# A change to a kernel

A Trainium2 kernel in raw Bass. Each change is traced through the code before it is run; then its result is given, and at the end why.

## The inputs

From the reference program:

~~~python
kernel_name = 'mk_xattn_ffn_d1_seqx_r4_fd9c96'
~~~

The reference program's inputs, by name, type and shape:

~~~text
x: float32 [4, 512, 512]
ctx_2048: float32 [4, 512, 512]
mask_BxSx4224_bf0: bool [4, 512, 1056]
L0_xattn_wq: float32 [512, 512]
L0_xattn_wk: float32 [512, 512]
L0_xattn_wv: float32 [512, 512]
L0_xattn_wo: float32 [512, 512]
L0_ffn_gate_w: float32 [64, 512]
L0_ffn_gate_up_proj: float32 [64, 512, 384]
L0_ffn_down_proj: float32 [64, 192, 512]
L0_ffn_shared_gate_w: float32 [384, 512]
L0_ffn_shared_up_w: float32 [384, 512]
L0_ffn_shared_down_w: float32 [512, 384]
~~~

## The kernel

This version passes the check below. Parts that the changes do not touch are left out, as marked.

~~~python
from contextlib import ExitStack
import numpy as np
import concourse.bass as bass
from concourse import mybir
F32 = mybir.dt.float32
F32R = mybir.dt.float32r
BF16 = mybir.dt.bfloat16
I32 = mybir.dt.int32
U32 = mybir.dt.uint32
ALU = mybir.AluOpType
ACT = mybir.ActivationFunctionType
AX = mybir.AxisListType
P = 128
B, S, D = 4, 512, 512
T = B * S
C = D // P
NT = S // P
KV = 2 * S
E, K, CAP = 64, 6, 128
I = 192
SI = 2 * I
EPS = 1e-5
SCALE = float(D) ** -0.5
ROWS = T + CAP
OVER = float(1 << 20)
BANKS = 4
FIRST = [("xnT", i) for i in range(NT)] + [("q", m) for m in range(C)] + [("k", m) for m in range(C)] + [("v", 0)]
def groups_of(more):
    nxt = more * 1
    return (
        [("pT", n) for n in range(6)] + [("v", 1), ("pT", 6), ("pT", 7), ("v", 2), ("v", 3)]
        + [("av", 0), ("av", 1)] + [("xnT", 0), ("xnT", 1)] * nxt + [("av", 2), ("av", 3)]
        + [("xnT", 2), ("xnT", 3)] * nxt + [("wo", i) for i in range(NT)]
        + [("q", 0), ("q", 1)] * nxt + [("x2T", i) for i in range(NT)] + [("q", 2), ("q", 3)] * nxt
        + ([("logitsT", 0), ("k", 0), ("logits", 0), ("k", 1), ("k", 2), ("k", 3), ("v", 0), ("pos", 0), ("pos", 1)]
           if more else [("logits", 0), ("logits", 1), ("pos", 0), ("tab", 0), ("tabw", 0)])
    )
GROUPS = {"first": FIRST, True: groups_of(True), False: groups_of(False)}
PER = len(GROUPS[True])
assert PER % BANKS == 0
AT = {key: {name: n for n, name in enumerate(groups)} for key, groups in GROUPS.items()}
SPLIT = {key: [g for g in groups if g[0] in ("xnT", "q", "k", "v", "pT", "av", "x2T")]
         for key, groups in GROUPS.items()}
SPLIT_AT = {key: {name: n for n, name in enumerate(groups)} for key, groups in SPLIT.items()}
FIRST_ITEMS = ["gate", "wq'", "wk'", "ctxT'", "wv'"]
ITEMS = ["ctx", "wo", "ctxT'", "wq'", "wk'", "wv'"]
LAST_ITEMS = ["ctx", "wo", "sg", "su", "sd"]
WSLOT = {"wq'": 0, "wk'": 1, "wv'": 0, "wo": 1}
def place(b, key, group):
    return AT[key][group] if key == "first" else len(FIRST) + b * PER + AT[key][group]
def split_place(b, key, group):
    if key == "first":
        return SPLIT_AT[key][group]
    return len(SPLIT["first"]) + b * len(SPLIT[True]) + SPLIT_AT[key][group]
def item_index(key, name):
    if key == "first":
        return FIRST_ITEMS.index(name)
    return len(FIRST_ITEMS) + (ITEMS if key else LAST_ITEMS).index(name)
def item_place(b, key, name):
    return item_index(key, name) + (0 if key == "first" else b * len(ITEMS))
def wait_alone(eng, sem, value, passed):
    eng.wait_ge(sem, value)
    eng.sem_inc(passed, 1)
def attention_and_router(nc, ctx, sem, t, table, x2_rows, second_sum, x2T_kept, kept):
    def sb(name, shape, dt=F32):
        return ctx.enter_context(nc.sbuf_tensor(name, shape, dt))
    def pair(name, shape):
        return sb(name + "_hi", shape, F32R), sb(name + "_lo", shape, F32R)
    ident, slot, rows, own = kept.ident, kept.slot, kept.rows, kept.own
    stage = sb("stage", [P, 2, C * D])
    w = pair("w", [P, 2, C * D])
    gate = sb("gate", [P, C, 2, E], F32R)
# ... lines 73 to 91 left out
    before = sb("before", [P, P], BF16)
# ... lines 93 to 116 left out
    earlier = sb("earlier", [P, NT + 1, E], BF16)
# ... lines 118 to 121 left out
    def plain(h):
        return h.bitcast(F32)
    def three(operand):
        return tuple(h[:, 0:3, :] for h in operand)
    kept.sg, kept.su = [tuple(h[:, 0:3, :].rearrange("p c n -> p (c n)") for h in k) for k in (kT, ctxT)]
    kept.sd = three(xnT)
    kept.shidT = tuple(h[:, C:C + 3, :] for h in pT)
    kept.x2T = {0: v, 1: v, 2: x2T, 3: x2T}
# ... lines 130 to 134 left out
    bank = ctx.enter_context(nc.psum_tensor("bank", [P, BANKS, 512], F32))
    scores = ctx.enter_context(nc.psum_tensor("scores", [P, 2, KV], F32))
# ... lines 137 to 174 left out
    kept.idx_ready = sem("idx_ready")
    kept.routed = sem("routed")
    kept.x2T_loaded = [sem("x2T_loaded0"), sem("x2T_loaded1")]
    kept.x2_stored, kept.base_stored, kept.pads_stored = x2_stored, base_stored, pads_stored
    kept.item_low, kept.shared_split = item_low, item_place(B - 1, False, "sd") + 1 + 2
    kept.attended = place(B - 1, False, ("av", C - 1)) + 1
    kept.rows_ready, kept.slots_free = rows_ready, slots_free
    kept.sum_cleared = sem("sum_cleared")
    kept.group_full, kept.projected = group_full, place(B - 1, False, ("wo", NT - 1)) + 1
# ... lines 184 to 189 left out
    def flat(operand):
        return tuple(h[:, :, :].rearrange("p c n -> p (c n)") for h in operand)
    def weight(name):
        return tuple(h[:, WSLOT[name], :].rearrange("p (c n) -> p c n", n=D) for h in w)
    def item_dest(name):
        if name in WSLOT:
            return tuple(h[:, WSLOT[name], :] for h in w)
        if name == "gate":
            return gate[:, :, 0, :], gate[:, :, 1, :]
        if name in ("sg", "su"):
            return kept.sg if name == "sg" else kept.su
        if name == "sd":
            return tuple(h.rearrange("p c n -> p (c n)") for h in kept.sd)
        return flat({"ctxT'": ctxT, "ctx": cx}[name])
    def item_stage(key, name):
        to = stage[:, item_index(key, name) % 2, :]
        if name == "gate":
            return to[:, 0:C * E].rearrange("p (c e) -> p c e", e=E)
        return to[:, 0:3 * D] if name in ("sg", "su", "sd") else to
    def split_dest(group):
        kind, n = group
        if kind in ("xnT", "x2T"):
            return tuple(h[:, :, n * P:(n + 1) * P] for h in (xnT if kind == "xnT" else x2T))
        if kind == "pT":
            i, c = n // 2, (n % 2) * 4
            return tuple(h[:, c:c + 4, i * P:(i + 1) * P] for h in pT)
        to = {"q": qT, "k": kT, "v": v, "av": qT}[kind]
        return tuple(h[:, n:n + 1, :] for h in to)
    def bank_of(key, group):
        return bank[:, (AT[key][group] + (0 if key == "first" else len(FIRST))) % BANKS, :]
    def split_source(key, group):
        inner = P if group[0] in ("xnT", "x2T", "pT") else 512
        return bank_of(key, group).rearrange("p (c n) -> p c n", n=inner)
# ... lines 223 to 285 left out
        def link(ins):
            steps[0] += 1
            ins.then_inc(pool_step, 1)
            pool.wait_ge(pool_step, steps[0])
# ... lines 290 to 313 left out
        def first_norm(n):
            pool.wait_ge(var_ready, n + 1)
            pool.tensor_tensor(rstd[:, :], veps[:, :], half[:, :], ALU.pow).then_inc(rstd_ready, 1)
# ... lines 317 to 345 left out
    def scalar(act, two):
        def high_item(b, key, name):
            n = item_index(key, name)
            loads = n // 2 + 1 if key == "first" else b * (len(ITEMS) // 2) + n // 2 + 1
            act.wait_ge(stage_loaded[n % 2], loads * 16)
            act.activation(item_dest(name)[0], item_stage(key, name), ACT.Copy).then_inc(item_high, 1)
        def after(b, key, group):
            act.wait_ge(group_full, place(b, key, group) + 1)
        def high(b, key, group):
            after(b, key, group)
            act.activation(split_dest(group)[0], split_source(key, group), ACT.Copy).then_inc(high_done, 1)
        def exp(b, i):
            act.wait_ge(negmax_ready, b * NT + i + 1)
            act.activation(pbuf[:, i % 2, :], scores[:, i % 2, :], ACT.Exp,
                           bias=negmax[:, i:i + 1], scale=SCALE,
                           accum_out=rowsum[:, i:i + 1]).then_inc(exp_done, 1)
        def body(b, more):
            def h(*groups):
                for group in groups:
                    high(b, more, group)
# ... lines 366 to 385 left out
            else:
                high_item(b, more, "sd")
                act.wait_ge(group_full, kept.projected)
                two.act_weights(act, 0, 2)
                two.act_silu(act, 0)
            if more:
                h(("q", 0), ("q", 1))
            h(*[("x2T", i) for i in range(NT)])
            if not more:
                two.act_high(act, 0)
                two.act_silu(act, 1)
            if more:
                high_item(b, more, "wk'")
                h(("q", 2), ("q", 3))
                high_item(b, more, "wv'")
                h(("k", 0))
            act.wait_ge(negtop_ready, b + 1)
# ... lines 403 to 410 left out
                    h(("k", 1))
            if not more:
                act.wait_ge(hot_ready, 1)
                for i in range(NT):
                    act.activation(hot_tok[:, i * K:(i + 1) * K, :], hot[:, i * K:(i + 1) * K, :], ACT.Copy,
                                   scale=value[:, i:i + 1]).then_inc(hot_tok_ready, 1)
                two.act_silu(act, 2)
                two.act_high(act, 1)
                two.act_high(act, 2)
                act.wait_ge(hot_w_made, 1)
                for n in range(2):
                    act.activation(hot_w[n][:, :, 0, :], hot[:, n * 2 * K:(n + 1) * 2 * K, :],
                                   ACT.Copy).then_inc(hot_w_high, 1)
            if more:
                h(("k", 2), ("k", 3))
            if more:
                h(("v", 0))
                act.wait_ge(x2_stored, (b + 1) * 16 * NT)
                exp(b + 1, 0)
                exp(b + 1, 1)
        for name in ("gate", "wq'"):
            high_item(0, "first", name)
        for i in range(NT):
# ... lines 434 to 448 left out
    def vector(dve, two):
        LINKS = 38
# ... lines 451 to 453 left out
        def link(ins, alone=False):
            step[0] += 1
            ins.then_inc(vec_step, 1)
            if batch[0] is None:
                first[0] = step[0]
                dve.wait_ge(vec_step, step[0])
            elif alone:
                wait_alone(dve, vec_step, batch[0] * LINKS + first[0] + step[0], passed)
            else:
                dve.wait_ge(vec_step, batch[0] * LINKS + first[0] + step[0])
        def low_item(b, key, name):
            dve.wait_ge(item_high, item_place(b, key, name) + 1)
            hi, lo = item_dest(name)
            dve.tensor_tensor(lo, item_stage(key, name), hi.bitcast(F32),
                              ALU.subtract).then_inc(item_low, 1)
        def low(b, key, group):
            dve.wait_ge(high_done, split_place(b, key, group) + 1)
            hi, lo = split_dest(group)
            dve.tensor_tensor(lo, split_source(key, group), hi.bitcast(F32),
                              ALU.subtract).then_inc(group_taken, 1)
        def layernorm_stats(by_tile=False):
            for i in range(NT):
                if by_tile:
                    dve.wait_ge(x_tile_loaded[i], 16)
                last = dve.bn_stats(stats[:, i, :], xn[:, i, :])
            link(last, alone=True)
            for i in range(NT):
                last = dve.bn_aggr(mv[:, i, :], stats[:, i, :])
            link(last)
            dve.tensor_scalar(veps[:, :], mv[:, :, 1], EPS, None, ALU.add).then_inc(var_ready, 1)
        def layernorm_apply():
            for i in range(NT):
                dve.tensor_scalar(xn[:, i, :], xn[:, i, :], mv[:, i, 0:1], rstd[:, i:i + 1],
                                  ALU.subtract, ALU.mult).then_inc(xn_ready, 1)
        def maximum(b, i):
            dve.wait_ge(scores_full, b * NT + i + 1)
            link(dve.reduce_max(mx[:, i:i + 1], scores[:, i % 2, :], AX.X))
            dve.tensor_scalar(negmax[:, i:i + 1], mx[:, i:i + 1], -SCALE, None,
                              ALU.mult).then_inc(negmax_ready, 1)
        def last_routes(b, after):
            products = kept.products
            tmp = products[0][:, 0:3 * E].rearrange("p (a e) -> p a e", e=E)
            two.dve_hid(dve, 0)
            two.dve_weights(dve, 0, 1)
            two.dve_low(dve, 0)
            two.dve_weights(dve, 1, 2)
            low_logits = products[3][:, 0:2 * E].rearrange("p (i e) -> p i e", e=E)
            for n in range(2):
                tiles = (2 * n, 2 * n + 1)
                after(("logits", n))
                sides = bank_of(False, ("logits", n))[:, 0:4 * E].rearrange("p (i h e) -> p i h e", h=2, e=E)
                link(dve.tensor_copy(low_logits, sides[:, :, 1, :]))
                link(dve.tensor_tensor(logits[:, 2 * n:2 * n + 2, :], sides[:, :, 0, :], low_logits, ALU.add))
                dve.nop().then_inc(group_taken, 1)
                for i in tiles:
                    last = dve.max(top8[:, i, :], logits[:, i, :])
            link(last)
            dve.tensor_scalar(negtop[:, :], top8[:, :, 0], -1.0, None, ALU.mult).then_inc(negtop_ready, 1)
            for i in range(NT):
                last = dve.max_index(arg8[:, i, :], top8[:, i, :], logits[:, i, :])
# ... lines 514 to 521 left out
            third = [products[k][:, 0:NT * E].rearrange("p (i e) -> p i e", e=E) for k in range(3)]
            for k in range(3):
                last = dve.tensor_tensor(third[k], hot_of[:, :, 2 * k, :], hot_of[:, :, 2 * k + 1, :], ALU.add)
            link(last)
            link(dve.tensor_tensor(chosen[:, :, :], third[0], third[1], ALU.add))
            dve.tensor_tensor(chosen_b[:, :, :], chosen[:, :, :], third[2], ALU.add).then_inc(chosen_ready, 1)
            two.dve_hid(dve, 1)
            after(("pos", 0))
            pos = bank_of(False, ("pos", 0))[:, 0:NT * E].rearrange("p (i e) -> p i e", e=E)
            for i in range(NT):
                last = dve.tensor_tensor(products[i][:, 0:K * E].rearrange("p (k e) -> p k e", e=E), hot_of[:, i, :, :],
                                         pos[:, i, :].unsqueeze(1).to_broadcast([P, K, E]), ALU.mult)
            link(last)
            dve.nop().then_inc(group_taken, 1)
# ... lines 536 to 538 left out
            link(last)
            for i in range(NT):
                dve.tensor_tensor(at_slot[i // 2][:, (i % 2) * K:(i % 2 + 1) * K, :],
                                  iota_s.unsqueeze(1).to_broadcast([P, K, CAP]),
                                  posk[:, i, :].unsqueeze(2).to_broadcast([P, K, CAP]),
                                  ALU.is_equal).then_inc(slots_hot, 1)
            two.dve_low(dve, 1)
            dve.wait_ge(kept.tab_loaded, 16)
            after(("tab", 0))
            added = bank_of(False, ("tab", 0))[:, 0:E]
            dve.scalar_tensor_tensor(out=tmp[:, 0, :], in0=added, scalar=0.0,
                                     in1=own[:, 0:1].to_broadcast([P, E]), op0=ALU.not_equal, op1=ALU.mult)
            link(dve.tensor_tensor(tmp[:, 1, :], added, kept.tab[:, :, 0], ALU.add))
            link(dve.tensor_tensor(kept.idx_all[:, 0:E], tmp[:, 1, :], tmp[:, 0, :], ALU.subtract))
            dve.nop().then_inc(group_taken, 1)
            dve.nop().then_inc(kept.idx_ready, 1)
            two.dve_hid(dve, 2)
            two.dve_low(dve, 2)
            dve.wait_ge(router_exp, (b + 1) * 2 * NT)
            link(dve.reciprocal(einv[:, :], esum[:, :]))
            link(dve.tensor_tensor(weight_k[:, :, :], e8[:, :, 0:K], einv[:, :].unsqueeze(2).to_broadcast([P, NT, K]),
                                   ALU.mult))
            dve.wait_ge(hot_tok_ready, NT)
            link(dve.tensor_tensor(hot, hot, weight_k[:, :, :].rearrange("p i k -> p (i k)").unsqueeze(2)
                                   .to_broadcast([P, NT * K, E]), ALU.mult))
            dve.nop().then_inc(hot_w_made, 1)
            for n in range(2):
# ... lines 566 to 575 left out
        def body(b, more):
            step[0] = 0
            batch[0] = b
            def after(group):
                dve.wait_ge(group_full, place(b, more, group) + 1)
            def l(*groups):
                for group in groups:
                    low(b, more, group)
            def second_norm(i):
                dve.wait_ge(rstd_ready, b * (NT + 1) + 1 + (1 if more else 0) + i + 1)
                dve.tensor_scalar(x2[:, i, :], res[:, i, :], mv2[:, i, 0:1], rstd2[:, i:i + 1],
                                  ALU.subtract, ALU.mult).then_inc(x2_ready, 1)
            maximum(b, 2)
            l(*[("pT", n) for n in range(4)])
# ... lines 590 to 656 left out
            link(last)
            dve.tensor_scalar(negtop[:, :], top8[:, :, 0], -1.0, None, ALU.mult).then_inc(negtop_ready, 1)
            for i in range(NT):
                last = dve.max_index(arg8[:, i, :], top8[:, i, :], logits[:, i, :])
# ... lines 661 to 732 left out
    def tensor(pe, two):
        def cols(n, width=P):
            return slice(n * width, (n + 1) * width)
        ALL = slice(None)
        def project(b, key, *groups):
            for group in groups:
                kind, m = group
                wt = weight("w" + kind + "'")
                claim(b, key, group)
                if kind == "v":
                    terms = [(at(xnT, ALL, c, cols(m)), at(wt, ALL, c, ALL)) for c in range(C)]
                else:
                    terms = [(at(wt, ALL, c, cols(m)), at(xnT, ALL, c, ALL)) for c in range(C)]
                chain(key, group, terms)
        def at(operand, *index):
            return tuple(h[index] for h in operand)
        def claim(b, key, group):
            pe.wait_ge(group_taken, place(b, key, group) + 1)
        def taken(b, key, group):
            pe.wait_ge(group_taken, place(b, key, group) + 1 + BANKS)
        def item(b, key, name):
            pe.wait_ge(item_low, item_place(b, key, name) + 1 + 2)
        def chain(key, group, terms):
            for n, (still, moving) in enumerate(terms):
                last = product(pe, bank_of(key, group), still, moving, n == 0, n == len(terms) - 1)
            last.then_inc(group_full, 1)
        def transposes(b, key, group, source):
            claim(b, key, group)
            for j in range(4):
                last = pe.transpose(bank_of(key, group)[:, cols(j)], source[:, cols(j)], ident[:, :])
            last.then_inc(group_full, 1)
        def scores_of(b, i):
            if i >= 2:
                pe.wait_ge(exp_done, b * NT + i - 1)
            for half_, keys in ((0, ctxT), (1, kT)):
                for c in range(C):
                    last = product(pe, scores[:, i % 2, cols(half_, S)], at(qT, ALL, c, cols(i)),
                                   at(keys, ALL, c, ALL), c == 0, c == C - 1)
            last.then_inc(scores_full, 1)
        def last_routes(b):
            two.pe_gate(pe, 1)
            for n in range(2):
                claim(b, False, ("logits", n))
                for i in (2 * n, 2 * n + 1):
                    taken(b, False, ("x2T", i))
                    for c in range(C):
                        sides = gate[:, c, :, :].rearrange("p h e -> p (h e)")
                        out = bank_of(False, ("logits", n))[:, cols(i % 2, 2 * E)]
                        pe.matmul(out, x2T[0][:, c, cols(i)], sides, start=c == 0, stop=False)
                        last = pe.matmul(out, x2T[1][:, c, cols(i)], sides, start=False, stop=c == C - 1)
                last.then_inc(group_full, 1)
            two.pe_up(pe, 1)
            pe.wait_ge(chosen_ready, b + 1)
            claim(b, False, ("pos", 0))
            for i in range(NT):
                pos = bank_of(False, ("pos", 0))[:, cols(i, E)]
                pe.matmul(pos, ones[:, :], earlier[:, 0, :], start=True, stop=False)
                for o in range(i):
                    pe.matmul(pos, ones[:, :], chosen_b[:, o, :], start=False, stop=False)
                last = pe.matmul(pos, before[:, :], chosen_b[:, i, :], start=False, stop=True)
            last.then_inc(group_full, 1)
            two.pe_gate(pe, 2)
            two.pe_up(pe, 2)
            claim(b, False, ("tab", 0))
            pe.wait_ge(hot_tok_ready, NT)
            for i in range(NT):
                pe.wait_ge(slots_hot, i + 1)
                for k in range(K):
                    a = i * K + k
                    last = pe.matmul(bank_of(False, ("tab", 0))[:, 0:E], at_slot[i // 2][:, a % (2 * K), :],
                                     hot_tok[:, a, :], start=a == 0, stop=a == NT * K - 1)
            last.then_inc(group_full, 1)
            two.pe_gate(pe, 3)
            two.pe_up(pe, 3)
            two.pe_prologue(pe)
            claim(b, False, ("tabw", 0))
            for a in range(NT * K):
                n = a // (2 * K)
                if a % (2 * K) == 0:
                    pe.wait_ge(hot_w_ready, n + 1)
                last = pe.matmul(bank_of(False, ("tabw", 0))[:, 0:2 * E], at_slot[n][:, a % (2 * K), :],
                                 hot_w[n][:, a % (2 * K), :, :].rearrange("p h e -> p (h e)"),
                                 start=a == 0, stop=a == NT * K - 1)
            last.then_inc(group_full, 1)
        def body(b, more):
            def pT_of(i):
                pe.wait_ge(exp_done, b * NT + i + 1)
                for n in (2 * i, 2 * i + 1):
                    transposes(b, more, ("pT", n), pbuf[:, i % 2, cols(n % 2, 512)])
            def next_xnT(*tiles):
                for i in tiles:
                    pe.wait_ge(xn_ready, (b + 1) * NT + i + 1)
                    transposes(b, more, ("xnT", i), xn[:, i, :])
# ... lines 826 to 849 left out
            for i in range(NT):
                claim(b, more, ("wo", i))
                for c in range(C):
                    if i == 0:
                        taken(b, more, ("av", c))
                    last = product(pe, bank_of(more, ("wo", i)), at(qT, ALL, c, cols(i)),
                                   at(wo, ALL, c, ALL), c == 0, c == C - 1)
                last.then_inc(group_full, 1)
            if more:
                taken(b, more, ("xnT", NT - 1))
                item(b, more, "wq'")
                project(b, more, ("q", 0), ("q", 1))
            if not more:
                item(b, more, "sd")
                two.pe_gate(pe, 0)
                two.pe_up(pe, 0)
            for i in range(NT):
                pe.wait_ge(x2_ready, b * NT + i + 1)
                transposes(b, more, ("x2T", i), x2[:, i, :])
            if not more:
                last_routes(b)
                return
# ... lines 872 to 875 left out
            for c in range(C):
                last = product(pe, bank_of(more, ("logitsT", 0))[0:E, :], (gate[:, c, 0, :], gate[:, c, 1, :]),
                               at(x2T, ALL, c, ALL), c == 0, c == C - 1)
            last.then_inc(group_full, 1)
# ... lines 880 to 918 left out
    return Programs(sync, gpsimd, scalar, vector, tensor)
def product(pe, out, still, moving, first, last):
    pe.matmul(out, still[0], moving[0], start=first, stop=False)
    pe.matmul(out, still[0], moving[1], start=False, stop=False)
    return pe.matmul(out, still[1], moving[0], start=False, stop=last)
GU = C * 2 * I
HP = 2 * P
RING = 3
EO = 4
PAIRS = [(b, m) for b in (0, B - 1, *range(1, B - 1)) for m in range(3)]
LEAD_PAIRS = 4
LEAD_TILES = 2
TILES_OF = {b: [(b, i) for i in range(NT)] for b in range(B)}
def shared_events():
    events = []
    for b in (0, B - 1, *range(1, B - 1)):
        for n, pair in enumerate(PAIRS):
            if pair[0] == b and n >= LEAD_PAIRS:
                events += [("gate", n), ("up", n)]
        events += [("down", tile) for tile in TILES_OF[b]]
    return [e for e in events if e[0] != "down" or e[1] not in TILES_OF[0][:LEAD_TILES]]
EVENT_AT = {2 * k: event for k, event in enumerate(shared_events())}
assert max(EVENT_AT) < E - 2
FILLED_LAST = {("up", n): 2 * k for k, (kind, n) in enumerate(shared_events()) if kind == "up"}
SETS = [("shared", tile) for tile in TILES_OF[0][:LEAD_TILES]]
# ... lines 944 to 947 left out
SET_NO = {what: r for r, what in enumerate(SETS)}
assert len(SETS) == E + T // P and len(SETS) % 2 == 0
PIECES = [("gu", 0, 0), ("gu", 0, 1), ("gu", 1, 0), ("gu", 1, 1), ("dn", 0, 0), ("gu", 2, 0), ("gu", 2, 1),
          ("dn", 1, 0), ("gu", 3, 0), ("gu", 3, 1)]
LEAD = len(PIECES)
# ... lines 953 to 955 left out
PIECE_NO = {piece: n for n, piece in enumerate(PIECES)}
def experts(nc, ctx, sem, t, table, x2_rows, second_sum, x2T_kept, kept):
    def sb(name, shape, dt=F32):
        return ctx.enter_context(nc.sbuf_tensor(name, shape, dt))
    KB = 256
    gu_raw = sb("gu_raw", [P, RING, GU])
    dn_raw = [sb(f"dn_raw{n}", [P, 2 * D]) for n in range(2)]
    gu = [(sb(f"gu_hi{n}", [P, GU], F32R), sb(f"gu_lo{n}", [P, GU], F32R)) for n in range(2)]
# ... lines 964 to 972 left out
    silu = sb("silu", [P, 2, KB])
# ... lines 974 to 976 left out
    kept.products = products
    xg = sb("xg", [P, 3, D])
    hid = sb("hid", [P, 2, HP])
# ... lines 980 to 982 left out
    xgT = sb("xgT_hi", [P, 2, D], F32R), sb("xgT_lo", [P, 2, D], F32R)
    dn_raw.append(sb("dn_raw2", [P, 2 * D]))
    ident, tab, idx_all = kept.ident, kept.tab, kept.idx_all
    ps_hidT = ctx.enter_context(nc.psum_tensor("ps_hidT", [P, 512], F32))
    ps_xgT = ctx.enter_context(nc.psum_tensor("ps_xgT", [P, 512], F32))
    ps_dn = ctx.enter_context(nc.psum_tensor("ps_dn", [P, 2, 512], F32))
    ps_gu = ctx.enter_context(nc.psum_tensor("ps_gu", [P, 2, 512], F32))
    ps_sh = ctx.enter_context(nc.psum_tensor("ps_sh", [P, 2, 512], F32))
# ... lines 991 to 994 left out
    weights_split = sem("weights_split")
    xgT_full = sem("xgT_full")
    xgT_high = sem("xgT_high")
    xgT_low = sem("xgT_low")
    gu_full = sem("gu_full")
    silu_ready = sem("silu_ready")
    hid_made = sem("hid_made")
# ... lines 1002 to 1004 left out
    sgate_full = sem("sgate_full")
    sup_full = sem("sup_full")
    ssilu_ready = sem("ssilu_ready")
    shid_made = sem("shid_made")
    shidT_high = sem("shidT_high")
    shidT_low = sem("shidT_low")
# ... lines 1011 to 1014 left out
    def half(part):
        return slice(part * GU // 2, (part + 1) * GU // 2)
    def cols(n, width=P):
        return slice(n * width, (n + 1) * width)
    def pair_banks(n):
        return ps_gu if n in (0, 2) else ps_sh
    def banks_before(n):
        return max(0, n - 2) if n < LEAD_PAIRS else n - 1
    def load_gu(sp, n):
        for part in range(2):
            if n >= RING:
                sp.wait_ge(weights_split, PIECE_NO["gu", n - RING, part] + 1)
            sp.dma_start(gu_raw[:, n % RING, half(part)], t["gate_up"][n][:, half(part)]
                         ).then_inc(gu_loaded[n % RING][part], 16)
    def load_dn(sp, n):
        to = dn_raw[n % RING]
        if n >= RING:
            sp.wait_ge(weights_split, PIECE_NO["dn", n - RING, 0] + 1)
        sp.dma_start(to[:, 0:D], t["down"][n][0:P, :]).then_inc(dn_loaded[n % RING], 16)
        sp.dma_start(to[0:I - P, D:2 * D], t["down"][n][P:I, :]).then_inc(dn_loaded[n % RING], 16)
    def load_x2T(sp, b):
        for h in range(2):
            to = kept.x2T[b][h].rearrange("p c n -> p (c n)") if b >= 2 else \
                kept.x2T[b][h][:, :, :].rearrange("p c n -> p (c n)")
            sp.dma_start(to.bitcast(F32), x2T_kept[b, h]).then_inc(kept.x2T_loaded[b // 2], 16)
    def before_last_rows(sp):
        sp.wait_ge(kept.slots_free, B)
        sp.dma_start(tab[:, :, :].rearrange("p e b -> p (e b)"),
                     table.rearrange("(s e) b -> s (e b)", s=CAP)).then_inc(kept.tab_loaded, 16)
        sp.wait_ge(kept.group_full, kept.attended)
        load_x2T(sp, 0)
        sp.wait_ge(kept.item_low, kept.shared_split)
        load_gu(sp, 0)
        load_dn(sp, 0)
        load_gu(sp, 1)
        load_gu(sp, 2)
# ... lines 1051 to 1071 left out
    def gpsimd(pool):
        def index(what):
            kind, n = what
            n = n if kind == "expert" else E + n[0] * NT + n[1]
            return bass.IndirectOffsetOnAxis(ap=idx_all[:, n:n + 1], axis=0)
        def gather(e):
            if e >= E:
                return
            if e >= 3:
                pool.wait_ge(xgT_full, e - 2)
            pool.indirect_dma_start(out=xg[:, e % 3, :], out_offset=None, in_=x2_rows,
                                    in_offset=index(("expert", e))).then_inc(gathered[e % 3], 16)
        def add_rows(what):
            r = SET_NO[what]
            if r >= 2:
                pool.wait_ge(added[r % 2], r // 2 * 16)
            pool.wait_ge(eo_ready, r + 1)
            pool.indirect_dma_start(out=(t["out"], second_sum)[r % 2], out_offset=index(what),
                                    in_=eo[r % EO], in_offset=None,
                                    compute_op=ALU.add).then_inc(added[r % 2], 16)
        pool.wait_ge(kept.x2_stored, 16 * NT * B)
        pool.wait_ge(kept.base_stored, 16 * NT * (B + 1))
        pool.wait_ge(kept.idx_ready, 1)
        for e in range(3):
            gather(e)
# ... lines 1097 to 1112 left out
        pool.wait_ge(summed, 16)
    def act_weights(act, first, past):
        for kind, n, part in PIECES[first:past]:
            if kind == "gu":
                act.wait_ge(gu_loaded[n % RING][part], n // RING * 16 + 16)
                act.activation(gu[n % RING][0][:, half(part)], gu_raw[:, n % RING, half(part)],
                               ACT.Copy).then_inc(weights_high, 1)
            else:
                act.wait_ge(dn_loaded[n % RING], n // RING * 32 + 32)
                hi, raw = dn[n % RING][0], dn_raw[n % RING]
                act.activation(hi[:, 0:D], raw[:, 0:D], ACT.Copy)
                act.activation(hi[0:I - P, D:2 * D], raw[0:I - P, D:2 * D], ACT.Copy).then_inc(weights_high, 1)
    def act_silu(act, n):
        act.wait_ge(sgate_full, n + 1)
        if n >= 2:
            act.wait_ge(shid_made, n - 1)
        act.activation(ssilu[n % 2], pair_banks(n)[:, 0, :], ACT.Silu).then_inc(ssilu_ready, 1)
    def act_high(act, n):
        act.wait_ge(shid_made, n + 1)
        act.activation(kept.shidT[0][:, n % 3, :], shid[n % 2], ACT.Copy).then_inc(shidT_high, 1)
    def scalar(act):
        def high_xgT(e):
            act.wait_ge(xgT_full, e + 1)
            act.activation(xgT[0][:, e % 2, :], ps_xgT[:, :], ACT.Copy).then_inc(xgT_high, 1)
        def high_hidT(e):
            act.wait_ge(hidT_full, e + 1)
            act.activation(hidT[0][:, e % 2, :], ps_hidT[:, 0:HP], ACT.Copy).then_inc(hidT_high, 1)
        def gate(e):
            act.wait_ge(gu_full, e + 1)
            act.activation(silu[:, e % 2, 0:I], ps_gu[:, e % 2, 0:I], ACT.Silu).then_inc(silu_ready, 1)
        def out_rows(what):
            r = SET_NO[what]
            act.wait_ge(dn_full, r + 1)
            if r >= EO:
                act.wait_ge(added[r % 2], (r // 2 - 1) * 16)
            scale = tab[:, what[1], 1:2] if what[0] == "expert" else 1.0
            act.activation(eo[r % EO], ps_dn[:, r % 2, :], ACT.Copy, scale=scale).then_inc(eo_ready, 1)
        act_silu(act, 3)
        high_xgT(0)
        out_rows(("shared", (0, 0)))
        act.wait_ge(kept.routed, 1)
        act_weights(act, 2, 4)
        high_xgT(1)
        act_weights(act, 4, 5)
        gate(0)
        high_xgT(2)
        out_rows(("shared", (0, 1)))
        act_weights(act, 5, 7)
        gate(1)
        high_xgT(3)
        high_hidT(0)
        act_weights(act, 7, 10)
        def step(e):
            kind, n = EVENT_AT[e - 1] if e - 1 in EVENT_AT else (None, None)
            if kind == "down":
                out_rows(("shared", n))
            elif kind == "gate":
                act_silu(act, n)
            if e + 1 < E:
                high_hidT(e + 1)
# ... lines 1173 to 1187 left out
    def subtract(dve, lo, x, hi):
        return dve.tensor_tensor(lo, x, hi.bitcast(F32), ALU.subtract)
    def dve_weights(dve, first, past):
        for kind, n, part in PIECES[first:past]:
            dve.wait_ge(weights_high, PIECE_NO[kind, n, part] + 1)
            if kind == "gu":
                hi, lo = gu[n % RING]
                subtract(dve, lo[:, half(part)], gu_raw[:, n % RING, half(part)],
                         hi[:, half(part)]).then_inc(weights_split, 1)
            else:
                (hi, lo), raw = dn[n % RING], dn_raw[n % RING]
                subtract(dve, lo[:, :], raw[:, 0:D], hi[:, 0:D])
                subtract(dve, hi[I - P:P, D:2 * D], raw[0:I - P, D:2 * D],
                         hi[0:I - P, D:2 * D]).then_inc(weights_split, 1)
    def dve_hid(dve, n):
        dve.wait_ge(ssilu_ready, n + 1)
        dve.wait_ge(sup_full, n + 1)
        if n >= 2:
            dve.wait_ge(shidT_high, n - 1)
        dve.tensor_tensor(shid[n % 2], ssilu[n % 2], pair_banks(n)[:, 1, :],
                          ALU.mult).then_inc(shid_made, 1)
    def dve_low(dve, n):
        dve.wait_ge(shidT_high, n + 1)
        subtract(dve, kept.shidT[1][:, n % 3, :], shid[n % 2],
                 kept.shidT[0][:, n % 3, :]).then_inc(shidT_low, 1)
    def low_xgT(dve, e):
        dve.wait_ge(xgT_high, e + 1)
        subtract(dve, xgT[1][:, e % 2, :], ps_xgT[:, :], xgT[0][:, e % 2, :]).then_inc(xgT_low, 1)
    def dve_prologue(dve):
        low_xgT(dve, 0)
        dve_hid(dve, 3)
    def vector(dve):
        def low_hidT(e):
            dve.wait_ge(hidT_high, e + 1)
            subtract(dve, hidT[1][:, e % 2, :], ps_hidT[:, 0:HP], hidT[0][:, e % 2, :]).then_inc(hidT_low, 1)
        def up(e):
            dve.wait_ge(silu_ready, e + 1)
            dve.tensor_tensor(hid[:, e % 2, 0:I], silu[:, e % 2, 0:I], ps_gu[:, e % 2, I:2 * I], ALU.mult)
            dve.tensor_tensor(hid[:, e % 2, I:HP], silu[:, e % 2, P:I], ps_gu[:, e % 2, I + P:2 * I],
                              ALU.mult).then_inc(hid_made, 1)
        dve_weights(dve, 2, 4)
        low_xgT(dve, 1)
        dve_weights(dve, 4, 5)
        up(0)
        low_xgT(dve, 2)
        dve_weights(dve, 5, 7)
        up(1)
        low_xgT(dve, 3)
        low_hidT(0)
        dve_weights(dve, 7, 10)
        def step(e):
            kind, n = EVENT_AT[e - 1] if e - 1 in EVENT_AT else (None, None)
            if kind == "up":
                dve_hid(dve, n)
            if e + 1 < E:
                low_hidT(e + 1)
            if e == 3:
                dve_low(dve, 3)
            mine = [PIECE_NO[p] for p in (("gu", e + 4, 0), ("gu", e + 4, 1), ("dn", e + 2, 0)) if p in PIECE_NO]
            if e + 4 < E:
                dve_weights(dve, mine[0], mine[0] + 1)
            if e + 2 < E:
                up(e + 2)
                dve_weights(dve, mine[-1] - (1 if e + 4 < E else 0), mine[-1] + 1)
            if kind == "up":
                dve_low(dve, n)
            if e + 4 < E:
                low_xgT(dve, e + 4)
        for e in range(E):
            step(e)
    def pe_half(pe, n, side, full):
# ... lines 1259 to 1261 left out
        if side == 0:
            if b != B - 1 and m == 0:
                pe.wait_ge(kept.x2T_loaded[b // 2], 64 if b == 1 else 32)
            if banks_before(n):
                pe.wait_ge(shid_made, banks_before(n))
        w = (kept.sg, kept.su)[side]
        for c in range(C):
            last = product(pe, out, [h[:, c * SI + m * P:c * SI + (m + 1) * P] for h in w],
                           [h[:, c, :] for h in x], c == 0, c == C - 1)
        last.then_inc(full, 1)
    def pe_gate(pe, n):
        pe_half(pe, n, 0, sgate_full)
    def pe_up(pe, n):
        pe_half(pe, n, 1, sup_full)
    def shared_down(pe, tile):
        b, i = tile
        r = SET_NO["shared", tile]
        if i == 0:
            pe.wait_ge(shidT_low, max(n for n, pair in enumerate(PAIRS) if pair[0] == b) + 1)
        if r >= 2:
            pe.wait_ge(eo_ready, r - 1)
        for m in range(3):
            last = product(pe, ps_dn[:, r % 2, :], [h[:, m, cols(i)] for h in kept.shidT],
                           [h[:, m, :] for h in kept.sd], m == 0, m == 2)
        last.then_inc(dn_full, 1)
    def rows(pe, e):
        pe.wait_ge(gathered[e % 3], e // 3 * 16 + 16)
        if e:
            pe.wait_ge(xgT_low, e)
        for c in range(C):
            last = pe.transpose(ps_xgT[:, cols(c)], xg[:, e % 3, cols(c)], ident[:, :])
        last.then_inc(xgT_full, 1)
    def pe_prologue(pe):
        rows(pe, 0)
        shared_down(pe, (0, 0))
    def tensor(pe):
        def gate_up(e):
            pe.wait_ge(xgT_low, e + 1)
            pe.wait_ge(weights_split, PIECE_NO["gu", e, 1] + 1)
            if e < 2:
                pe.wait_ge(shid_made, 3)
            else:
                pe.wait_ge(hid_made, e - 1)
            w = [h[:, :] for h in gu[e % RING]]
            for c in range(C):
                last = product(pe, ps_gu[:, e % 2, 0:2 * I], [h[:, e % 2, cols(c)] for h in xgT],
                               [h[:, cols(c, 2 * I)] for h in w], c == 0, c == C - 1)
            last.then_inc(gu_full, 1)
        def transpose_hidden(e):
            pe.wait_ge(hid_made, e + 1)
            if e:
                pe.wait_ge(hidT_low, e)
            for c in range(2):
                last = pe.transpose(ps_hidT[:, cols(c)], hid[:, e % 2, cols(c)], ident[:, :])
            last.then_inc(hidT_full, 1)
        def down(e):
            r = SET_NO["expert", e]
            pe.wait_ge(hidT_low, e + 1)
            pe.wait_ge(weights_split, PIECE_NO["dn", e, 0] + 1)
            pe.wait_ge(eo_ready, r - 1)
            out = ps_dn[:, r % 2, :]
            (h_hi, h_lo), (w_hi, w_lo) = [h[:, e % 2, :] for h in hidT], dn[e % RING]
            product(pe, out, (h_hi[:, 0:P], h_lo[:, 0:P]), (w_hi[:, 0:D], w_lo[:, :]), True, False)
            pe.matmul(out, h_hi[:, P:HP], w_hi[:, D:2 * D], start=False, stop=False)
            pe.matmul(out, h_lo[:, P:HP], w_hi[:, D:2 * D], start=False, stop=True).then_inc(dn_full, 1)
        rows(pe, 1)
        gate_up(0)
        rows(pe, 2)
        shared_down(pe, (0, 1))
        gate_up(1)
        rows(pe, 3)
        pe.wait_ge(kept.routed, 1)
        transpose_hidden(0)
        def step(e):
            down(e)
            if e + 1 < E:
                transpose_hidden(e + 1)
            if e + 2 < E:
                gate_up(e + 2)
            if e + 4 < E:
                rows(pe, e + 4)
            kind, n = EVENT_AT[e] if e in EVENT_AT else (None, None)
            if kind == "gate":
                pe_gate(pe, n)
            elif kind == "up":
                pe_up(pe, n)
            elif kind == "down":
                shared_down(pe, n)
        for e in range(E):
            step(e)
    two = Programs(sync, gpsimd, scalar, vector, tensor)
    two.before_last_rows = before_last_rows
    two.act_weights, two.act_silu, two.act_high = act_weights, act_silu, act_high
    two.dve_weights, two.dve_hid, two.dve_low, two.dve_prologue = dve_weights, dve_hid, dve_low, dve_prologue
    two.pe_gate, two.pe_up, two.pe_prologue = pe_gate, pe_up, pe_prologue
    return two
class Programs:
    def __init__(self, sync, gpsimd, scalar, vector, tensor):
        self.sync, self.gpsimd, self.scalar, self.vector, self.tensor = sync, gpsimd, scalar, vector, tensor
class Kept:
    pass
def build(nc, t):
    table = nc.dram_tensor("table", (E * CAP, 2), F32, kind="Internal").ap()
    x2_rows = nc.dram_tensor("x2_rows", (ROWS, D), F32, kind="Internal").ap()
    second_sum = nc.dram_tensor("second_sum", (ROWS, D), F32, kind="Internal").ap()
    x2T_kept = nc.dram_tensor("x2T_kept", (B - 1, 2, P, C * S), F32, kind="Internal").ap()
    with ExitStack() as ctx:
        def sem(name):
            return ctx.enter_context(nc.semaphore(name))
        kept = Kept()
        kept.ident = ctx.enter_context(nc.sbuf_tensor("ident", [P, P], F32))
        kept.own = ctx.enter_context(nc.sbuf_tensor("own", [P, T // P], F32))
        kept.slot = ctx.enter_context(nc.sbuf_tensor("slot", [P, NT, K], I32))
        kept.rows = ctx.enter_context(nc.sbuf_tensor("rows", [P, NT, K, 2], F32))
        kept.tab = ctx.enter_context(nc.sbuf_tensor("tab", [P, E, 2], F32))
        kept.idx_all = ctx.enter_context(nc.sbuf_tensor("idx_all", [P, E + T // P], I32))
        kept.tab_loaded = sem("tab_loaded")
# ... lines 1379 to 1384 left out
            def _(sp):
                one.sync(sp, two.before_last_rows)
                two.sync(sp)
            @block.gpsimd
            def _(pool):
                one.gpsimd(pool)
                two.gpsimd(pool)
            @block.scalar
            def _(act):
                one.scalar(act, two)
                two.scalar(act)
            @block.vector
            def _(dve):
                one.vector(dve, two)
                two.vector(dve)
            @block.tensor
            def _(pe):
                one.tensor(pe, two)
                two.tensor(pe)
def kernel(x, ctx_2048, mask_BxSx4224_bf0, L0_xattn_wq, L0_xattn_wk, L0_xattn_wv, L0_xattn_wo,
# ... lines 1405 to 1408 left out
    def chunked(w):
        n = w.shape[1]
        return np.ascontiguousarray(w.reshape(-1, P, n).transpose(1, 0, 2).reshape(P, -1))
    def arr(a):
        return np.asarray(a)
# ... lines 1414 to 1431 left out
    t = {name: nc.dram_tensor(name + "_in", a.shape, mybir.dt.from_np(a.dtype), kind="ExternalInput").ap()
         for name, a in arrays.items()}
    t["out"] = nc.dram_tensor("out_rows", (ROWS, D), F32, kind="ExternalOutput").ap()
# ... lines 1435 to 1438 left out
~~~

## The check

Each version is built for the chip and then run in the instruction-level simulator with its race detector on. The run must end, and the outputs must be finite and agree with the reference within bounds. A version can fail by a data race, a semaphore race, a deadlock, NaN or inf, wrong values, a read of memory that it has not written, or a refusal by the build. The simulator fills memory that was never written with NaN and refuses most reads of bytes that still belong to an earlier tile.

## Change 1, to the kernel above

~~~diff
--- before.py
+++ after.py
@@ -393,7 +393,6 @@
             h(*[("x2T", i) for i in range(NT)])
             if not more:
                 two.act_high(act, 0)
-                two.act_silu(act, 1)
             if more:
                 high_item(b, more, "wk'")
                 h(("q", 2), ("q", 3))
@@ -414,6 +413,7 @@
                 for i in range(NT):
                     act.activation(hot_tok[:, i * K:(i + 1) * K, :], hot[:, i * K:(i + 1) * K, :], ACT.Copy,
                                    scale=value[:, i:i + 1]).then_inc(hot_tok_ready, 1)
+                two.act_silu(act, 1)
                 two.act_silu(act, 2)
                 two.act_high(act, 1)
                 two.act_high(act, 2)
@@ -421,6 +421,8 @@
                 for n in range(2):
                     act.activation(hot_w[n][:, :, 0, :], hot[:, n * 2 * K:(n + 1) * 2 * K, :],
                                    ACT.Copy).then_inc(hot_w_high, 1)
+                act.wait_ge(kept.idx_ready, 1)
+                two.act_weights(act, 2, 4)
             if more:
                 h(("k", 2), ("k", 3))
             if more:
@@ -496,7 +498,6 @@
             two.dve_hid(dve, 0)
             two.dve_weights(dve, 0, 1)
             two.dve_low(dve, 0)
-            two.dve_weights(dve, 1, 2)
             low_logits = products[3][:, 0:2 * E].rearrange("p (i e) -> p i e", e=E)
             for n in range(2):
                 tiles = (2 * n, 2 * n + 1)
@@ -525,7 +526,7 @@
             link(last)
             link(dve.tensor_tensor(chosen[:, :, :], third[0], third[1], ALU.add))
             dve.tensor_tensor(chosen_b[:, :, :], chosen[:, :, :], third[2], ALU.add).then_inc(chosen_ready, 1)
-            two.dve_hid(dve, 1)
+            two.dve_weights(dve, 1, 2)
             after(("pos", 0))
             pos = bank_of(False, ("pos", 0))[:, 0:NT * E].rearrange("p (i e) -> p i e", e=E)
             for i in range(NT):
@@ -542,7 +543,7 @@
                                   iota_s.unsqueeze(1).to_broadcast([P, K, CAP]),
                                   posk[:, i, :].unsqueeze(2).to_broadcast([P, K, CAP]),
                                   ALU.is_equal).then_inc(slots_hot, 1)
-            two.dve_low(dve, 1)
+            two.dve_hid(dve, 1)
             dve.wait_ge(kept.tab_loaded, 16)
             after(("tab", 0))
             added = bank_of(False, ("tab", 0))[:, 0:E]
@@ -552,6 +553,7 @@
             link(dve.tensor_tensor(kept.idx_all[:, 0:E], tmp[:, 1, :], tmp[:, 0, :], ALU.subtract))
             dve.nop().then_inc(group_taken, 1)
             dve.nop().then_inc(kept.idx_ready, 1)
+            two.dve_low(dve, 1)
             two.dve_hid(dve, 2)
             two.dve_low(dve, 2)
             dve.wait_ge(router_exp, (b + 1) * 2 * NT)
@@ -770,7 +772,7 @@
                                    at(keys, ALL, c, ALL), c == 0, c == C - 1)
             last.then_inc(scores_full, 1)
         def last_routes(b):
-            two.pe_gate(pe, 1)
+            two.pe_up(pe, 0)
             for n in range(2):
                 claim(b, False, ("logits", n))
                 for i in (2 * n, 2 * n + 1):
@@ -781,6 +783,7 @@
                         pe.matmul(out, x2T[0][:, c, cols(i)], sides, start=c == 0, stop=False)
                         last = pe.matmul(out, x2T[1][:, c, cols(i)], sides, start=False, stop=c == C - 1)
                 last.then_inc(group_full, 1)
+            two.pe_gate(pe, 1)
             two.pe_up(pe, 1)
             pe.wait_ge(chosen_ready, b + 1)
             claim(b, False, ("pos", 0))
@@ -862,7 +865,6 @@
             if not more:
                 item(b, more, "sd")
                 two.pe_gate(pe, 0)
-                two.pe_up(pe, 0)
             for i in range(NT):
                 pe.wait_ge(x2_ready, b * NT + i + 1)
                 transposes(b, more, ("x2T", i), x2[:, i, :])
@@ -1150,11 +1152,10 @@
         act_silu(act, 3)
         high_xgT(0)
         out_rows(("shared", (0, 0)))
+        gate(0)
+        high_xgT(1)
         act.wait_ge(kept.routed, 1)
-        act_weights(act, 2, 4)
-        high_xgT(1)
         act_weights(act, 4, 5)
-        gate(0)
         high_xgT(2)
         out_rows(("shared", (0, 1)))
         act_weights(act, 5, 7)
@@ -1213,25 +1214,25 @@
     def low_xgT(dve, e):
         dve.wait_ge(xgT_high, e + 1)
         subtract(dve, xgT[1][:, e % 2, :], ps_xgT[:, :], xgT[0][:, e % 2, :]).then_inc(xgT_low, 1)
+    def up(dve, e):
+        dve.wait_ge(silu_ready, e + 1)
+        dve.tensor_tensor(hid[:, e % 2, 0:I], silu[:, e % 2, 0:I], ps_gu[:, e % 2, I:2 * I], ALU.mult)
+        dve.tensor_tensor(hid[:, e % 2, I:HP], silu[:, e % 2, P:I], ps_gu[:, e % 2, I + P:2 * I],
+                          ALU.mult).then_inc(hid_made, 1)
     def dve_prologue(dve):
         low_xgT(dve, 0)
         dve_hid(dve, 3)
+        dve_weights(dve, 2, 4)
+        up(dve, 0)
+        low_xgT(dve, 1)
     def vector(dve):
         def low_hidT(e):
             dve.wait_ge(hidT_high, e + 1)
             subtract(dve, hidT[1][:, e % 2, :], ps_hidT[:, 0:HP], hidT[0][:, e % 2, :]).then_inc(hidT_low, 1)
-        def up(e):
-            dve.wait_ge(silu_ready, e + 1)
-            dve.tensor_tensor(hid[:, e % 2, 0:I], silu[:, e % 2, 0:I], ps_gu[:, e % 2, I:2 * I], ALU.mult)
-            dve.tensor_tensor(hid[:, e % 2, I:HP], silu[:, e % 2, P:I], ps_gu[:, e % 2, I + P:2 * I],
-                              ALU.mult).then_inc(hid_made, 1)
-        dve_weights(dve, 2, 4)
-        low_xgT(dve, 1)
         dve_weights(dve, 4, 5)
-        up(0)
         low_xgT(dve, 2)
         dve_weights(dve, 5, 7)
-        up(1)
+        up(dve, 1)
         low_xgT(dve, 3)
         low_hidT(0)
         dve_weights(dve, 7, 10)
@@ -1247,7 +1248,7 @@
             if e + 4 < E:
                 dve_weights(dve, mine[0], mine[0] + 1)
             if e + 2 < E:
-                up(e + 2)
+                up(dve, e + 2)
                 dve_weights(dve, mine[-1] - (1 if e + 4 < E else 0), mine[-1] + 1)
             if kind == "up":
                 dve_low(dve, n)
@@ -1291,22 +1292,24 @@
         for c in range(C):
             last = pe.transpose(ps_xgT[:, cols(c)], xg[:, e % 3, cols(c)], ident[:, :])
         last.then_inc(xgT_full, 1)
+    def gate_up(pe, e):
+        pe.wait_ge(xgT_low, e + 1)
+        pe.wait_ge(weights_split, PIECE_NO["gu", e, 1] + 1)
+        if e < 2:
+            pe.wait_ge(shid_made, 3)
+        else:
+            pe.wait_ge(hid_made, e - 1)
+        w = [h[:, :] for h in gu[e % RING]]
+        for c in range(C):
+            last = product(pe, ps_gu[:, e % 2, 0:2 * I], [h[:, e % 2, cols(c)] for h in xgT],
+                           [h[:, cols(c, 2 * I)] for h in w], c == 0, c == C - 1)
+        last.then_inc(gu_full, 1)
     def pe_prologue(pe):
         rows(pe, 0)
         shared_down(pe, (0, 0))
+        gate_up(pe, 0)
+        rows(pe, 1)
     def tensor(pe):
-        def gate_up(e):
-            pe.wait_ge(xgT_low, e + 1)
-            pe.wait_ge(weights_split, PIECE_NO["gu", e, 1] + 1)
-            if e < 2:
-                pe.wait_ge(shid_made, 3)
-            else:
-                pe.wait_ge(hid_made, e - 1)
-            w = [h[:, :] for h in gu[e % RING]]
-            for c in range(C):
-                last = product(pe, ps_gu[:, e % 2, 0:2 * I], [h[:, e % 2, cols(c)] for h in xgT],
-                               [h[:, cols(c, 2 * I)] for h in w], c == 0, c == C - 1)
-            last.then_inc(gu_full, 1)
         def transpose_hidden(e):
             pe.wait_ge(hid_made, e + 1)
             if e:
@@ -1324,11 +1327,9 @@
             product(pe, out, (h_hi[:, 0:P], h_lo[:, 0:P]), (w_hi[:, 0:D], w_lo[:, :]), True, False)
             pe.matmul(out, h_hi[:, P:HP], w_hi[:, D:2 * D], start=False, stop=False)
             pe.matmul(out, h_lo[:, P:HP], w_hi[:, D:2 * D], start=False, stop=True).then_inc(dn_full, 1)
-        rows(pe, 1)
-        gate_up(0)
         rows(pe, 2)
         shared_down(pe, (0, 1))
-        gate_up(1)
+        gate_up(pe, 1)
         rows(pe, 3)
         pe.wait_ge(kept.routed, 1)
         transpose_hidden(0)
@@ -1337,7 +1338,7 @@
             if e + 1 < E:
                 transpose_hidden(e + 1)
             if e + 2 < E:
-                gate_up(e + 2)
+                gate_up(pe, e + 2)
             if e + 4 < E:
                 rows(pe, e + 4)
             kind, n = EVENT_AT[e] if e in EVENT_AT else (None, None)
~~~

### Trace

1. The diff, in order.
 - ACT `body`: `act_silu(act, 1)` moves from after `act_high(act, 0)` to after the `hot_tok` copies (reads `ps_sh[:, 0]`, writes `ssilu[1]`).
 - ACT: `wait_ge(kept.idx_ready, 1)` and `act_weights(act, 2, 4)` are added after the `hot_w` copies (`gu[1]` high, `weights_high`).
 - DVE `last_routes`: `dve_weights(1, 2)` moves to after `chosen_ready`; `dve_hid(1)` to after `slots_hot`; `dve_low(1)` to after `idx_ready`.
 - PE: `pe_up(0)` moves behind the x2T transposes; `pe_gate(1)` behind the logits groups.
 - ACT `scalar`: `gate(0)` and `high_xgT(1)` now precede the `routed` wait.
 - DVE prologue: gains `dve_weights(2, 4)`, `up(0)`, `low_xgT(1)`; `up` now takes the engine.
 - PE prologue: gains `gate_up(0)`, `rows(1)`; `gate_up` now takes the engine.

2. Names. `up(dve, e)` and `gate_up(pe, e)` are defined in `experts` beside their callers, and every printed call passes the engine: `up(dve, 0)`, `up(dve, 1)`, `up(dve, e + 2)`, `gate_up(pe, 0)`, `gate_up(pe, 1)`, `gate_up(pe, e + 2)`. Operands and engines are unchanged, so no new legality question arises.

3. Does the first part deadlock? PE runs `pe_gate(0)`, the x2T transposes, `pe_up(0)`, then logits. DVE `dve_hid(0)` needs `ssilu_ready >= 1` and `sup_full >= 1`. ACT `act_silu(0)` needs only `sgate_full >= 1`, given before the transposes. ACT `act_high(0)` waits `shid_made >= 1`, after its x2T highs. PE `pe_up(0)` waits on nothing from these. No cycle. `chosen_ready` follows the logits, and PE reaches it after `pe_gate(1)`, `pe_up(1)`; for n = 1 `banks_before` is 0, so nothing holds them.

4. Does the middle part deadlock? ACT finishes `hot_tok`, then `act_silu(1)` (`sgate_full >= 2`, already given). DVE gives `slots_hot` 1..4, then `dve_hid(1)` on `ssilu_ready >= 2`, then the tab group. PE gives tab after `slots_hot` 4 and `hot_tok_ready` 4, neither behind `dve_hid(1)`. ACT `act_silu(2)` needs `sgate_full >= 3`, given by `pe_gate(2)` after pos. `act_high(1)` needs `shid_made >= 2`. `act_high(2)` needs 3, from `dve_hid(2)`, which needs only `act_silu(2)` and `sup_full` 3. It closes.

5. Does the end deadlock? ACT after `hot_w_made` makes `hot_w` high, waits `idx_ready` (DVE raised it earlier) and splits pieces 2 and 3. Then `act_silu(3)`, `high_xgT(0)`, `out_rows`, `gate(0)`. PE `gate_up(0)` waits `xgT_low >= 1`, `weights_split >= 2`, `shid_made >= 3`; DVE supplies them without needing `gu_full` first. `up(0)` needs `silu_ready` 1 from `gate(0)`, which needs `gu_full` 1. `rows(1)` waits `xgT_low >= 1`, then `high_xgT(1)` and `low_xgT(1)` follow. The place where `dve_prologue` is called lies in left-out lines. The printed orders show no cycle; `routed` is waited on only afterwards.

6. Count-based waits. `weights_high` still rises in the order of pieces 0, 1, 2, 3 on ACT alone, and `weights_split` in the same order on DVE. `shid_made` still goes 1, 2, 3, 4. `silu_ready` and `hid_made` keep their orders. No count changes meaning.

7. PSUM pairs: which bank pair does each lead pair use? `pair_banks`: n = 0 and 2 use `ps_gu`, n = 1 and 3 use `ps_sh`. Pair 2 must follow the readers of pair 0, and pair 3 the readers of pair 1. `banks_before(2)` = max(0, 0) = 0 and `banks_before(3)` = 1. So `pe_gate(2)` waits on no `shid_made`, and `pe_gate(3)` only on `shid_made >= 1`. Pair 1's readers finish only at `shid_made` 2. The explicit wait is short by one, so any order must come from other waits.

8. Pair 2 after pair 0: PE waits `chosen_ready` before `pe_gate(2)`. On DVE `dve_hid(0)` precedes `chosen_ready`, and the linked waits on `vec_step` lie between. `dve_hid(0)` itself waited for `act_silu(0)`. Pair 2 remains ordered.

9. Pair 3 after pair 1, before the change: `dve_hid(1)` stood ahead of `after(("pos", 0))` and of the `slots_hot` increments, and had itself waited for `act_silu(1)`. PE waits `slots_hot` 4 in the tab group before `pe_gate(3)`. That carried the order despite the wait of only 1.

10. Pair 3 after pair 1, now. PE's waits before `pe_gate(3)` are: `chosen_ready`, `claim` of tab, `hot_tok_ready >= 4`, `slots_hot` 1..4, and `shid_made >= 1`. `act_silu(1)` is issued after the fourth `hot_tok` copy, so `hot_tok_ready` 4 says nothing of it. `dve_hid(1)` is issued after the fourth `is_equal`, so `slots_hot` 4 says nothing of it. Could `claim` carry it? It waits for a bank group, and tab's index less four is x2T 3, taken long before. Could `shid_made >= 1`? `dve_hid(0)` satisfies it. In `pe_up(3)` side is 1, so it adds no wait of this kind.

11. Could a left-out line of `pe_half` close it? Lines 1259 to 1261 are left out; `b`, `m`, `x` and `out` must come from them. The bank wait itself is printed, with value 1. PAIRS[3] is (3, 0), where b equals B - 1, so even the `x2T_loaded` wait is skipped.

12. Consequence: `pe_gate(3)` writes `ps_sh[:, 0]` with nothing ordering it after the read by `act_silu(1)`, and `pe_up(3)` writes `ps_sh[:, 1]` with nothing ordering it after the read by `dve_hid(1)`. The Trainium skill says engines run apart, and its PSUM page says that a TensorE write beside a ScalarE or VectorE read of one bank and quadrant collides, so a semaphore must guard the bank. In time, the reads may well finish first; that is luck, not order.

13. Remaining places. `gate_up(0)` writes `ps_gu[:, 0]` after `shid_made >= 3`, which covers pair 2. `ssilu[1]` is rewritten by `act_silu(3)` after `shid_made >= 2`, and `shid[1]` by `dve_hid(3)` after `shidT_high >= 2`; both hold. Whether `products`, `hot`, `silu`, `hid` or `gu[1]` share bytes is in left-out lines and is not judged.

14. Weighing: no deadlock and no miscounted wait is found. The unordered pair on `ps_sh` exists on every schedule as a missing order, and a race detector should be expected to report it before any wrong value appears. The forecast is a data race on the `ps_sh` banks between pair 1's readers and pair 3's matmuls.

Verdict before the run: it fails with a data race (chance of passing: 12 in 100).

### Result

The version failed with a data race.

~~~text
PsumBankConflict: PSUM bank conflict (core 0): PE WRITE(ps_sh) and the earlier Activation READ(ps_sh) both use PSUM bank 6, partitions 0-31, and nothing orders them: the earlier instruction is Activation instruction #213 and engine PE is only synchronized with Activation instructions through #212.
Prior Instruction I-1915 : ACT Activation wait:S[sgate_full]>=2 out=[dt.float32@ssilu1_set:[[512, 128], [1, 512]]] in=[dt.float32@ps_sh_set:[[1024, 128], [1, 512]], 0, 1, 0] func=ActivationFunctionType.Silu  update:S[ssilu_ready]++1
Current Instruction I-6079 :  PE Matmult wait:S[shid_made]>=1 out=[dt.float32@ps_sh_set:[[1024, 128], [1, 512]]] in=[dt.float32r@pT_hi_set:[[4096, 128], [1, 512]], dt.float32r@kT_hi_set:[[2048, 128], [1, 128]]] start_tensor_calc=True stop_tensor_calc=False tile_size=(128, 128) tile_position=(0, 0) 
~~~

## Trying a fix

Steps 7, 10 and 12 found this: PE I-6079 is pair 3's gate matmul on ps_sh with only shid_made>=1, and Activation I-1915, #213, is act_silu(1); PE reached #212. banks_before must demand n - 1; pair 2's zero is the same slip.

~~~diff
--- before.py
+++ after.py
@@ -1022,5 +1022,5 @@
         return ps_gu if n in (0, 2) else ps_sh
     def banks_before(n):
-        return max(0, n - 2) if n < LEAD_PAIRS else n - 1
+        return max(0, n - 1)
     def load_gu(sp, n):
         for part in range(2):
~~~

Pair 3 now waits for shid_made 2, raised by dve_hid(1), which itself waited for act_silu(1); both reads of ps_sh are ordered. Pair 2 waits for 1. dve_hid(1) needs neither tab nor pair 3, so no cycle arises, and later pairs keep their values. The remaining risk is the moved gu[1], silu and hid writes, whose possible sharing of bytes rests on left-out lines. Chance of passing: 82 in 100.

The patched version passed the check.

The run confirms that the patch cures the race on `ps_sh` with the change kept; the patched version was not run on a chip. Pair 2's new wait for 1 is already met through `chosen_ready`, and no run tested it alone. For n of 4 and more `n - 1` is short by one too, since pair n - 1 also uses `ps_sh`; there `hid_made` carries the order, and `n` would state it.

## Why change 1 failed

The count must cover the readers of the last pair in the same banks, unless another wait carries that order. `dve_hid(1)`, which had itself waited for `ssilu_ready` 2, once stood ahead of the `slots_hot` increments that PE awaits, and this protected the short wait. On a chip, as the Trainium skill's PSUM page has it, an overlap of the two raises `PSUM_COLLISION` and spoils the read; whether they overlap in time is not run.

The trace in hindsight. Step 10 decided it, prepared by steps 7 and 9: it went through the waits of PE before `pe_gate(3)` and found none covering `act_silu(1)`. Its list leaves out the `claim` of `("pos", 0)`, which reaches back only to `("x2T", 2)`, and the earlier waits of the logits groups; none of them covers `act_silu(1)` either.

Two remarks are false, without effect on the forecast. Step 4 says that `dve_hid(2)` needs only `act_silu(2)` and `sup_full` 3, but it also waits for `shidT_high` 1, which `act_high(0)` gives early, so the chain still closes. Step 14 says that no miscounted wait is found, although step 7 had found the bank wait of pair 3 short by one.

The result settles that the left-out lines of `pe_half` hold no rescuing wait. The second race named in step 12, `pe_up(3)` against `dve_hid(1)`, is not in the message, but the same short wait leaves it open; the patched version removes it too. Step 5 rested partly on an unseen call of `dve_prologue`, and step 13 left byte sharing unjudged; the patched version meets neither as a failure. The remark in step 12 that the reads may finish first is a guess, not run.

To carry over. When a reader of a reused PSUM bank is moved later on its queue, recompute the reuse wait as a number, and check whether the old order came from an unrelated semaphore that the move leaves behind.
